# A change to a kernel

A Trainium2 kernel in Tile. Each change is traced through the code before it is run; then its result is given, and at the end why.

## The inputs

The reference program's inputs, by name, type and shape:

~~~text
x: float32 [8, 256, 512]
fside_S2_0: float32 [256]
ctx_2048: float32 [8, 256, 512]
mask_BxSx4224_bf0: bool [8, 256, 1056]
L0_attn_Wq: float32 [512, 512]
L0_attn_Wk: float32 [128, 512]
L0_attn_Wv: float32 [128, 512]
L0_attn_Wo: float32 [512, 512]
L0_attn_lambda_q1: float32 [16]
L0_attn_lambda_k1: float32 [16]
L0_attn_lambda_q2: float32 [16]
L0_attn_lambda_k2: float32 [16]
L0_attn_ln_w: float32 [32]
L0_xattn_k: float32 [32, 512]
L0_ffn_gate_up_proj: float32 [8, 704, 512]
L0_ffn_down_proj: float32 [8, 512, 352]
L0_ffn_router_w: float32 [8, 512]
L1_attn_w_qkv: float32 [1536, 512]
L1_attn_w_o: float32 [512, 512]
L1_xattn_wq: float32 [512, 512]
L1_xattn_wk: float32 [512, 512]
L1_xattn_wv: float32 [512, 512]
L1_xattn_wo: float32 [512, 512]
L1_ffn_W_gate: float32 [16, 512]
L1_ffn_W_qkv: float32 [1536, 512]
~~~

## The kernel

This version passes the check below. Parts that the changes do not touch are left out, as marked.

~~~python
import math
from bisect import insort
from contextlib import ExitStack
import concourse.bass as bass
import concourse.tile as tile
from concourse import mybir
from concourse._compat import with_exitstack
from concourse.masks import make_identity
F32 = mybir.dt.float32
BF16 = mybir.dt.bfloat16
AF = mybir.ActivationFunctionType
ALU = mybir.AluOpType
AX = mybir.AxisListType
PSUM = bass.MemoryType.PSUM
P = 128
B, S, D = 8, 256, 512
NT = B * S // P
TPG = 4
NG = NT // TPG
GT = TPG * P
KB = D // P
EPS = 1e-5
FAR = 1.0e30
H0, HD0 = 16, 16
LAMBDA_INIT = 0.8 - 0.6 * math.exp(-0.3 * 12)
H1, HD1 = 16, 32
NHEAD = 8
# ... lines 28 to 31 left out
NB = 2 * B * S // P + E - 1
NS = 2 * B * S // P + E // 2
ROWS = B * S + P
PH = NT // 2
NE = (PH * 2 * P - E * (P - 1) - 1) // P + 1
NKB = PH + H1 - 1
@with_exitstack
def decoder_kernel(ctx: ExitStack, tc: tile.TileContext, a: dict, out: bass.AP):
# ... lines 40 to 44 left out
    small = ctx.enter_context(tc.tile_pool(name="small", bufs=4))
    def x_tiles(pool):
        return [pool.tile([P, D], F32, tag=f"x{t}", name=f"x{t}") for t in range(NT)]
    rt = ctx.enter_context(tc.tile_pool(name="m_rt", bufs=1))
# ... lines 49 to 83 left out
    def evacuate(dst, src):
# ... lines 85 to 96 left out
    def load_w(slot, at, src, cols, behind=None):
        view = slot[:, at : at + KB * cols].rearrange("p (k c) -> p k c", k=KB)
        ins = nc.sync.dma_start(out=view, in_=src.rearrange("(k p) c -> p k c", p=P))
        if behind:
            wait_for(ins.ins, behind, "not among the tokens' transfers")
# ... lines 102 to 110 left out
    def norm_later(dst, src, later=lambda f: f()):
# ... lines 112 to 120 left out
    def transpose(psum, dst, src, tag="tr"):
# ... lines 122 to 128 left out
    MM, TR = 0.86, 0.45
    def product_steps(tile, lhsT, rhs, done):
        ps = []
        def step(k):
            if k == 0:
                ps.append(tile())
            nc.tensor.matmul(
                ps[0], lhsT=lhsT(k), rhs=rhs(k), start=(k == 0), stop=(k == KB - 1)
            )
            if k == KB - 1:
                done(ps[0])
        return [(MM, lambda k=k: step(k)) for k in range(KB)]
    def turned(pools, dst, src, tag="mm"):
# ... lines 142 to 145 left out
    def turned_group(work, pools, g, tag="xT"):
        xT = []
        def step(ti):
            if ti == 0:
                xT.append(work.tile([P, KB, GT], F32, tag=tag, name="xT", bufs=1))
            turned(pools, xT[0][:, :, ti * P : (ti + 1) * P], x[g * TPG + ti])
        return xT, [(0, [(TR, lambda ti=ti: step(ti))]) for ti in range(TPG)]
    def add_norm_later(work, t, ps, at):
        r = work.tile([P, D], F32, tag="row", name="res", bufs=3)
        nc.vector.tensor_tensor(r, ps, x[t], ALU.add)
        at(1, "mid", norm_later(x[t], r, lambda f: at(0, "end", f)))
    class Pipeline:
        def __init__(self):
            self.steps = []
# ... lines 160 to 169 left out
    def diff_attention():
# ... lines 171 to 194 left out
        for i in range(KB):
            dst = wq[:, :, i * P : (i + 1) * P].rearrange("p k (n d) -> p k n d", d=HD0)
# ... lines 197 to 202 left out
        half = const.tile([P, 2], F32, tag="half", name="half")
# ... lines 204 to 225 left out
        def prepare(work, pools, g, at, here):
# ... lines 227 to 229 left out
            xT, need = turned_group(work, pools, g)
            def values(ti, ps=[]):
                if ti == 0:
                    ps.append(pools.tile([P, TPG, P], F32, tag="mm", name="ps_v"))
# ... lines 234 to 250 left out
                        lambda: pools.tile([P, GT], F32, tag="mm", name="ps_k"),
# ... lines 252 to 283 left out
        def gather(work, pools, at, yT, n, c, o, r):
            k = c // 2 % 2 * 2 + c // 4
            y = yT[:, k, :]
            if c % 2 == 0:
                nc.vector.tensor_tensor(y, o, r, ALU.mult)
                return
            d = work.tile([P, S], F32, tag="second", name="second")
            nc.vector.scalar_tensor_tensor(d, o, nlam, r, ALU.mult, ALU.mult)
            nc.gpsimd.tensor_tensor(y, y, d, ALU.add)
            if n < B - 1:
                return
            sq = squares(n)[:, k, :]
            def sums():
                ps = pools.tile([P, 2, 4], F32, tag="mm", name="ps_ss")
                for i in range(2):
                    nc.tensor.matmul(
                        ps[:, i, :], lhsT=sq[:, i * P : (i + 1) * P], rhs=quad, start=True, stop=True
                    )
                rr = small.tile([P, 2 * 4], F32, tag="rr", name="rr")
                nc.vector.tensor_scalar(
                    rr, ps.rearrange("p i t -> p (i t)"), 1.0 / 32, EPS, ALU.mult, ALU.add
                )
                wide = work.tile([P, 2 * 4, 32], F32, tag="wide2", name="wide2")
                at(0, "end", lambda: nc.gpsimd.tensor_tensor(rr, rr, neg_half[:, :8], ALU.pow))
                at(1, "mid", lambda: nc.scalar.copy(wide, rr.unsqueeze(2).broadcast_to([P, 8, 32])))
                at(1, "fill", [(TR / 2, lambda: scale(wide))])
            def scale(wide):
                pt = pools.tile([P, 2, P], F32, tag="mm", name="pt_rr")
                for i in range(2):
                    nc.tensor.transpose(
                        pt[:, i, :], wide[:, 4 * i : 4 * i + 4, :].rearrange("p t d -> p (t d)"), ident
                    )
                nc.vector.tensor_tensor(y, y, pt.rearrange("p i q -> p (i q)"), ALU.mult)
                if k == 1:
                    last.extend(out_tile(work, pools, 2 * n + i, yT, at) for i in range(2))
                    for steps in last:
                        at(0, "fill", steps[: KB - 1])
                elif k == KB - 1:
                    for steps in last:
                        at(0, "fill", steps[KB - 1 :])
            at(1, "mid", lambda: nc.scalar.activation(sq, y, AF.Square))
            at(1, "fill", [(0.4, sums)])
# ... lines 326 to 339 left out
                ps = pools.tile([P, H0], F32, tag="mm", name="ps_ss")
# ... lines 341 to 357 left out
                pt = pools.tile([P, KB, P], F32, tag="mm", name="pt_rr")
# ... lines 359 to 366 left out
                at(1, "fill", out_tile(work, pools, t0 + i, yT, at))
# ... lines 368 to 373 left out
    def long_conv(router, load_experts, xh, ch, ps_t, meanwhile):
        skip = a["fside_S2_0"]
        with ExitStack() as st:
# ... lines 377 to 382 left out
            tokens = ctx_d.rearrange("p k (b i s) -> p k b i s", b=B, i=2)
# ... lines 384 to 386 left out
            def turn(t):
                transpose(ps_t, xh[t % 2][:, :, t // 2, :], x[t])
# ... lines 389 to 392 left out
            for h in range(NH):
# ... lines 394 to 400 left out
                kv = work.tile([P, KB, B, NHEAD, NHEAD], F32, tag="kv", name="kv")
# ... lines 402 to 446 left out
                if h == NH // 2 - 1:
                    tiles, choose, send, table = route(ps_t, xv, i)
# ... lines 449 to 458 left out
        at = pool.tile([P, m], F32, tag="fm_at", name="fm_at")
# ... lines 460 to 486 left out
    def experts(rt):
# ... lines 488 to 510 left out
        before = rt.tile([P, P], F32, tag="before", name="before")
# ... lines 512 to 515 left out
        slots = rt.tile([P, 2, NT], mybir.dt.int32, tag="slots", name="slots")
# ... lines 517 to 531 left out
        def router(work, rows_late):
# ... lines 533 to 536 left out
            nc.gpsimd.affine_select(
# ... lines 538 to 540 left out
                fill=0.0,
# ... lines 542 to 554 left out
            def route(ps_t, xv, half):
                tiles = list(range(half, NT, 2))
# ... lines 557 to 594 left out
                def choose():
# ... lines 596 to 616 left out
                def send():
                    ps = ps_t.tile(shape, F32, tag="tr", name="ps_pl")
                    nc.tensor.matmul(ps, lhsT=before, rhs=o, start=True, stop=False)
                    nc.tensor.matmul(ps, lhsT=ones, rhs=taken, start=False, stop=True)
                    place = rt.tile(shape, F32, tag="place", name="place", bufs=2)
                    nc.vector.tensor_tensor(
                        place, ps, base.unsqueeze(1).broadcast_to(shape), ALU.add
                    )
                    for j, oj in enumerate((o1, o2)):
                        nc.vector.tensor_tensor(oj, oj, place, ALU.mult)
                        sj = rt.tile([P, PH], F32, tag="sj", name="sj", bufs=2)
                        nc.vector.tensor_reduce(sj, oj, AX.X, ALU.add)
                        nc.vector.tensor_copy(slots[:, j, half:NT:2], sj)
                    why = "every token has its own slots"
                    for i, t in enumerate(tiles):
                        for j in range(2):
                            ins = nc.gpsimd.indirect_dma_start(
                                out=xs[:, :],
                                out_offset=bass.IndirectOffsetOnAxis(
                                    ap=slots[:, j, t : t + 1], axis=0
                                ),
                                in_=xn[i],
                                in_offset=None,
                            )
                            for group in ("dispatch0", "dispatch1"):
                                tc.declare_no_dep(ins.ins, group=group, reason=why)
                            tc.add_to_no_dep_group(f"dispatch{half}", ins.ins)
                            if half == 0:
                                sent.append(ins.ins.name)
# ... lines 646 to 657 left out
        def block_table(ps_t, counts, half):
# ... lines 659 to 689 left out
            end = t8("end")
# ... lines 691 to 695 left out
            first = t8("first")
# ... lines 697 to 708 left out
            row = rt.tile([P, NB], F32, tag="row", name="row_b")[:, :count]
# ... lines 710 to 740 left out
        def blocks(ps_t, buffers, late_tokens, meanwhile):
            with ExitStack() as st:
                late = st.enter_context(tc.tile_pool(name="m_dn", bufs=1, side="right", reuse_waits="tile"))
                work = st.enter_context(tc.tile_pool(name="m_work", bufs=2, side="right", reuse_waits="tile"))
                psum = st.enter_context(tc.tile_pool(name="m_ps", bufs=2, space=PSUM))
                xb, behind = {}, []
                why = "made on the chip by a minimum with the last one"
                def load(b):
                    half = int(b >= NE)
                    n = b - half * NE
                    e = nc.values_load(
                        tables["ex", half][0:1, n : n + 1],
                        engines=(mybir.EngineType.PE,),
                        min_val=0,
                        max_val=E - 1,
                        skip_runtime_bounds_check_because=why,
                    )
                    row = nc.values_load(
                        tables["row", half][0:1, n : n + 1],
                        engines=(mybir.EngineType.SP,),
                        min_val=0,
                        max_val=E * ROWS - P,
                        skip_runtime_bounds_check_because=why,
                    )
                    to = buffers[b % len(buffers)]
                    ins = nc.sync.dma_start(out=to, in_=xs[bass.ds(row, P), :])
                    if half == 0:
                        tc.declare_no_dep(
                            ins.ins,
                            group="dispatch1",
                            reason="all slots of these blocks are of tokens of the first half",
                        )
                        for name in sent:
                            wait_for(ins.ins, name, "the tokens of the first half")
                    xb[b] = e, row, to
# ... lines 776 to 785 left out
                xT = {}
                def turn(b):
                    xT[b] = work.tile([P, KB, P], F32, tag="xT", name="xT_b")
                    if b < NE:
                        turned(ps_t, xT[b], xb[b][2], "tr")
                    else:
                        transpose(ps_t, xT[b], xb[b][2])
                def gate_up(b):
                    e, row, _ = xb.pop(b)
# ... lines 795 to 808 left out
                def down(then=lambda: None):
                    b, e, row, h = behind.pop(0)
# ... lines 811 to 834 left out
                tiles, choose, send, table = late_tokens
# ... lines 836 to 841 left out
                ):
# ... lines 843 to 854 left out
                    down(lambda: turn(4))
                    send()
                    gate_up(4)
                    load(8)
                    down(lambda: turn(5))
                    table()
                    for b in range(5, NE):
                        if b == NE - 2:
                            load(NE)
                            load(NE + 1)
                        gate_up(b)
                        down(lambda: turn(b + 1))
                load(NE + 2)
                for b in range(NE, NS):
                    if b + 3 < NS:
                        load(b + 3)
                    gate_up(b)
                    stored = down(lambda: b + 1 < NS and turn(b + 1))
                    if b == NE + 9:
                        meanwhile(stored)
                while behind:
                    down()
                count = nc.values_load(
# ... lines 878 to 880 left out
                    skip_runtime_bounds_check_because="a count of blocks",
                )
                assert NB - NS <= len(buffers)
                with tc.If(count > NS - NE):
                    for b in range(NS, NB):
                        load(b)
                    for b in range(NS, NB):
                        turn(b)
# ... lines 889 to 891 left out
                    while behind:
                        down()
        def combine(t, buffers):
# ... lines 895 to 897 left out
            def load():
                nc.sync.dma_start(out=x[t], in_=xd[t])
                for j in range(2):
                    nc.gpsimd.indirect_dma_start(
                        out=y[j],
                        out_offset=None,
                        in_=ys[:, :],
                        in_offset=bass.IndirectOffsetOnAxis(ap=slots[:, j, t : t + 1], axis=0),
                    )
            def add(later=lambda f: f()):
# ... lines 908 to 911 left out
                norm.append(norm_later(x[t], x[t], later))
            return load, add, lambda: norm[0]()
        return clear_slots, load_experts, load_gu_last, router, blocks, combine, wide, (before, ones)
    def causal_attention(name, prepare, finish, upb=KB, gather=None):
# ... lines 916 to 921 left out
        with ExitStack() as st:
# ... lines 923 to 928 left out
            for i in range(2):
                neg.append(work.tile([P, 3, 4, upb], F32, tag=f"neg{i}", name="neg", bufs=1))
                n = work.tile([P, 2, 4, 32], BF16, tag=f"terms{i}", name="terms", bufs=1)
                nc.vector.memset(n, 0.0)
                terms.append(n)
# ... lines 934 to 941 left out
            def maxima(u):
                g, b, c = unit(u)
                q, k, _ = groups[g]
                ps = ps_sc.tile([P, 4, D], F32, tag="sc", name="ps_q")
                block = ps[:, :, : 3 * P].rearrange("p s (j k) -> p s j k", j=3)
                for j, (i, keys) in enumerate(((0, 0), (1, 1), (1, 0))):
                    for s in range(4):
                        rows = slice(32 * s, 32 * s + 32)
                        nc.tensor.matmul(
                            block[:, s, j, :],
                            lhsT=q(rows, c, b * S + i * P, P),
                            rhs=k(rows, c, b * S + keys * P, P),
# ... lines 954 to 956 left out
                d = work.tile([P, 3, 4, P], F32, tag="rows", name="rows", bufs=1 if name == "s" else 2)
                nc.scalar.copy(d.rearrange("p j s k -> p s j k"), block)
                rows = d[:, 0:2].rearrange("p j s k -> p (j s) k")
                nc.gpsimd.affine_select(
                    out=rows,
                    in_=rows,
                    compare_op=ALU.is_ge,
                    fill=-FAR,
# ... lines 965 to 982 left out
            def turn(n):
                ps = pools.tile([P, 2, P], F32, tag="mm", name="ps_n")
                for i in range(2):
                    for s in range(4):
                        nc.tensor.matmul(
                            ps[32 * s : 32 * s + 32, i, :],
                            lhsT=terms[n % 2][:, i, s, :],
                            rhs=ident_b,
                            start=True,
                            stop=True,
                        )
                negT[n] = work.tile([P, S], BF16, tag="negT", name="negT")
                nc.scalar.copy(negT[n], ps.rearrange("p i c -> p (i c)"))
            def weights(u):
                g, b, c = unit(u)
                q, k, _ = groups[g]
                ps = ps_sc.tile([P, 4, D], F32, tag="sc", name="ps_k")
                block = ps[:, :, : 3 * P].rearrange("p s (j q) -> p s j q", j=3)
                for j in range(2):
                    at = 1 if j else slice(0, 3, 2)
                    for s in range(4):
                        rows = slice(32 * s, 32 * s + 32)
                        nc.tensor.matmul(
                            block[:, s, at, :],
                            lhsT=k(rows, c, b * S + j * P, P),
                            rhs=q(rows, c, b * S + j * P, P * (2 - j)),
# ... lines 1009 to 1011 left out
                    for s in range(4):
                        rows = slice(32 * s, 32 * s + 32)
                        nc.tensor.matmul(
                            block[:, s, at, :],
                            lhsT=take[rows, c : c + 1].broadcast_to([32, P]),
                            rhs=negT[u // upb][rows, j * P :],
# ... lines 1018 to 1022 left out
                nc.gpsimd.affine_select(
# ... lines 1024 to 1026 left out
                    fill=0.0,
# ... lines 1028 to 1033 left out
            def products(u):
                g, b, c = unit(u)
                v = groups[g][2]
                p = pT.pop(u)
# ... lines 1038 to 1051 left out
                first = p[:, 0:3:2] if late else p[:, 0:4:3]
                for j in range(2 if late else 1):
                    for s in range(4):
                        nc.tensor.matmul(
                            ps[32 * s : 32 * s + 32, 1, j * P :],
                            lhsT=ones_v,
                            rhs=p[:, 1, s, :] if j else first[:, :, s, :],
# ... lines 1059 to 1065 left out
                if gather:
                    gather(work, pools, at, yT[u // upb], u // upb, c, ps[:, 0, :], r)
# ... lines 1068 to 1070 left out
            units = upg * NG
# ... lines 1072 to 1076 left out
            due = [0]
            def at(slots, place, f):
                if place == "due":
                    at(slots, "start", lambda: insort(queue, f, key=lambda piece: piece[0]))
                elif place == "fill":
                    after.append((now[0] + slots, f))
                    after.sort(key=lambda piece: piece[0])
                else:
                    events.setdefault((now[0] + slots, place), []).append(f)
            def happen(place):
                for f in events.pop((now[0], place), []):
                    f()
            def fill(budget):
                while budget > 0.3:
                    if not current:
                        if after and after[0][0] <= now[0]:
                            due[0] = units + 99
                            current.extend(after.pop(0)[1])
                        elif queue:
                            due[0], steps = queue.pop(0)
                            current.extend(steps)
                        else:
                            return 0.0
                    c, f = current.pop(0)
# ... lines 1101 to 1103 left out
            def begin(g):
                pieces, *groups[g] = prepare(work, pools, g, at, now[0])
                queue.extend((upg * g + slot, steps) for slot, steps in pieces)
                assert queue == sorted(queue, key=lambda piece: piece[0])
            def need(slot):
                spent = 0.0
                while (current and due[0] <= slot) or (queue and queue[0][0] <= slot):
                    while current:
                        c, f = current.pop(0)
                        f()
                        spent += c
                    if queue and queue[0][0] <= slot:
                        due[0], steps = queue.pop(0)
                        current.extend(steps)
                return spent
            def pressure(u):
                total = most = 0.0
                begun = [(due[0], current)] if current and due[0] < units + 99 else []
                for slot, steps in begun + queue:
                    total += sum(c for c, _ in steps)
                    most = max(most, total / max(1, slot - u))
                return most
            def sums(u):
                nonlocal per_batch
                if lag <= u < units + lag:
                    products(u - lag)
                    if (u - lag) % upb == upb - 1:
                        n = (u - lag) // upb
                        per_batch = finish(work, pools, 2 * n, yT.pop(n), at)
            begin(0)
            need(0)
            per_batch = 0.0
            left = 0.0
            for u in range(units + lag + 2):
# ... lines 1138 to 1140 left out
                if u < units:
# ... lines 1142 to 1145 left out
                    left = fill(left + short)
                    sums(u)
                    happen("mid")
                    if u >= wait:
                        weights(u - wait)
                    if u % upg == upb and u // upg + 1 < NG:
                        begin(u // upg + 1)
                    left = fill(left + rate - short - MM) - need(u + 1)
                    if u and u % upb == 0:
                        turn(u // upb - 1)
                    left = fill(left + MM)
# ... lines 1157 to 1159 left out
                else:
                    if u < units + wait:
                        weights(u - wait)
                    sums(u)
                    happen("mid")
                    left = fill(left + rate) - need(u + 1)
                    if u == units:
                        turn(B - 1)
                happen("end")
            while after or current or events:
                now[0] += 1
                happen("start")
                happen("mid")
                fill(9.0)
                happen("end")
    def feature_block(pools, r, xT, w, at, c, scale=1.0):
        cs = slice(at + c * P, at + (c + 1) * P)
        return product_steps(
            lambda: pools.tile([P, GT], F32, tag="mm", name="ps_f"),
            lambda k: w[:, k, cs],
            lambda k: xT[0][:, k, :],
            lambda ps: nc.scalar.mul(r[:, c, :], ps, scale),
        )
    def token_block(pools, xT, w, at, ti, done):
        return product_steps(
            lambda: pools.tile([P, D], F32, tag="mm", name="ps_t"),
            lambda k: xT[0][:, k, ti * P : (ti + 1) * P],
# ... lines 1187 to 1191 left out
            lambda: pools.tile([P, D], F32, tag="mm", name="ps_o"),
# ... lines 1193 to 1200 left out
    def self_attention(wqkv, wo, arrive):
        for steps in zip(*[arrive(t) for t in range(TPG)]):
            for f in steps:
                f()
        def prepare(work, pools, g, at, here):
            qT = work.tile([P, KB, GT], F32, tag="qT", name="qT")
            kT = work.tile([P, KB, GT], F32, tag="kT", name="kT")
            v = work.tile([P, TPG, D], F32, tag="v", name="v_s")
            xT, need = turned_group(work, pools, g)
            for c in range(KB):
                need.append((c, feature_block(pools, qT, xT, wqkv, 0, c, HD1**-0.5)))
                need.append((c, feature_block(pools, kT, xT, wqkv, D, c)))
            if g + 1 < NG:
                for ti in range(TPG):
                    load, add, norm = arrive((g + 1) * TPG + ti)
                    first = max(0, 2 * KB * g - 1 + ti)
                    at(first - here, "end", load)
                    at(first - here + 1, "mid", lambda add=add: add(lambda f: at(0, "end", f)))
                    at(first - here + 2, "mid", norm)
            for ti in range(TPG):
                need.append(
                    (
                        5 + ti // 2 * (4 if g == NG - 1 else 2),
                        token_block(
                            pools, xT, wqkv, 2 * D, ti,
                            lambda ps, ti=ti: nc.scalar.copy(v[:, ti, :], ps),
# ... lines 1227 to 1229 left out
            return (
                need,
                lambda rows, c, at, n: qT[rows, c, at : at + n],
                lambda rows, c, at, n: kT[rows, c, at : at + n],
                lambda k, h: v[:, k, 32 * h : 32 * h + 32],
            )
        def finish(work, pools, t0, yT, at):
            for i in range(2):
                done = lambda ps, t=t0 + i: add_norm_later(work, t, ps, at)
                at(1, "fill", out_block(pools, yT, i, wo, done))
            return 2 * KB * MM
        causal_attention("s", prepare, finish)
    def cross_weights(w):
        return [
            load_w(w, i * D * KB, a[f"L1_xattn_{n}"], D)
            for i, n in enumerate(("wq", "wk", "wv", "wo"))
        ]
    def quadrants(m):
        return [[m[:, 2 * j : 2 * j + 2, i * S : (i + 1) * S] for j in range(2)] for i in range(2)]
    def seven_weights(work, w, eng):
        (a11, a12), (a21, a22) = quadrants(w)
# ... lines 1251 to 1253 left out
        eng.tensor_tensor(sums[2], a12, sums[1], ALU.subtract)
        eng.tensor_tensor(a21, a11, a21, ALU.subtract)
        return a11, a12, sums[1], a21, a22, sums[0], sums[2]
    def seven_tokens(work, xT):
        (b11, b21), (b12, b22) = quadrants(xT)
        t = work.tile([P, 3, 2, S], F32, tag="ts", name="ts", bufs=1)
        nc.vector.tensor_tensor(t[:, 0], b12, b11, ALU.subtract)
        nc.vector.tensor_tensor(t[:, 1], b22, t[:, 0], ALU.subtract)
# ... lines 1262 to 1268 stand in the diff
            for i in range(2):
                project(
                    ps[:, i, :],
                    lambda k: rows[n][:, k, i * P : (i + 1) * P],
# ... lines 1273 to 1278 stand in the diff
        p1, u2 = part("p1"), part("u2")
        add = lambda out, ps, other: nc.vector.tensor_tensor(out, ps, other, ALU.add)
        nc.scalar.copy(p1, product(0))
        add(dst(0, 0), product(1), p1)
        add(u2, product(2), p1)
        u3 = part("p1")
        add(u3, product(3), u2)
        add(dst(1, 0), product(4), u3)
        ps = product(5)
        add(dst(1, 1), ps, u3)
        add(u2, ps, u2)
        add(dst(0, 1), product(6), u2)
    def cross_attention(wq, wk, wv, wo, half):
        scale = D**-0.5
        def batch(work, pools, ps_s, n, qT, kT, v, cx, ctxT):
            q0 = n % 2 * S
            sc, sm = [], []
            def scores():
                for i in range(2):
                    ps = ps_s.tile([P, 2 * S], F32, tag="sc", name="ps_x")
# ... lines 1299 to 1304 left out
                    sc.append(work.tile([P, 2 * S], F32, tag="sc", name="sc_x"))
                    sm.append(small.tile([P, 1], F32, tag="xsm", name="xsm"))
                    nc.scalar.activation(sc[i], ps, AF.Exp, bias=mx, scale=scale, accum_out=sm[i])
                    nc.vector.reciprocal(sm[i], sm[i])
            def products():
# ... lines 1310 to 1312 left out
                yT.append(work.tile([P, KB, S], F32, tag="yT", name="yT_x", bufs=1))
                for f in range(0, KB, 2):
                    po = pools.tile([P, 2, S], F32, tag="pv", name="po_x", bufs=2)
                    for i in range(2):
                        cols = slice((f + i) * P, (f + i + 1) * P)
                        project(
                            po[:, i, :],
                            lambda k: cx[:, k, cols] if k < 2 else v[:, q0 // P + k - 2, cols],
                            lambda k: pT[:, k, :],
                        )
                    nc.scalar.copy(yT[0][:, f : f + 2, :], po)
            def out():
                for i in range(2):
                    ps = pools.tile([P, D], F32, tag="mm", name="ps_o")
                    project(
# ... lines 1328 to 1334 stand in the diff
            return scores, products, out
        with ExitStack() as st:
            work = st.enter_context(tc.tile_pool(name="x_work", bufs=2))
            pools = st.enter_context(tc.tile_pool(name="x_ps", bufs=4, space=PSUM))
            ps_s = st.enter_context(tc.tile_pool(name="x_pss", bufs=2, space=PSUM))
            wq7 = seven_weights(work, wq, nc.vector)
            wk7 = seven_weights(work, wk, nc.gpsimd)
            wv7 = seven_weights(work, wv, nc.gpsimd)
            pipe = Pipeline()
            for g in range(NG):
                ctxs = []
                for n in range(2 * g, 2 * g + 2):
                    cx = work.tile([P, 2, D], F32, tag="cx", name="cx_x")
                    nc.sync.dma_start(out=cx, in_=cin[:, 2 * n : 2 * n + 2, :])
                    ctxT = work.tile([P, KB, S], F32, tag="ctxT", name="ctxT_x")
                    nc.sync.dma_start(out=ctxT, in_=ctx_d[:, :, n * S : (n + 1) * S])
                    ctxs.append((cx, ctxT))
                xT = work.tile([P, KB, GT], F32, tag="xT", name="xT", bufs=1)
                for ti in range(TPG):
                    transpose(pools, xT[:, :, ti * P : (ti + 1) * P], x[g * TPG + ti], "mm")
# ... lines 1355 to 1369 stand in the diff
                        transpose(pools, xt, x[(g - 1) * TPG + ti], "mm")
                        half.gate(pools, (g - 1) * TPG + ti, lambda k: xt[:, k, :])
                if g == NG - 2:
# ... lines 1373 to 1386 stand in the diff
    def routed_weights(w):
        return load_w(w, 0, a["L1_ffn_W_qkv"], 3 * D), load_w(
# ... lines 1389 to 1396 stand in the diff
            self.top = pool.tile([P, PH], F32, tag=f"top{first}", name="top")
# ... lines 1398 to 1403 stand in the diff
            ps = pools.tile([P, H1], F32, tag="mm", name="ps_g")
            project(ps, xT, lambda k: self.wg[:, k, :])
            nc.vector.tensor_copy(self.logits[:, t - self.first, :], ps)
        def choose(self):
            self.ind = self.tile([PH, H1], "ind")
            softmax_small(self.pool, self.logits, H1)
            first_max(self.pool, self.logits, H1, idx_h, self.top, self.ind)
            self.taken = self.tile([PH, H1], "taken_h")
            nc.vector.memset(self.taken[:, 0, :], 0.0)
            for i in range(1, PH):
# ... lines 1414 to 1417 left out
            nc.vector.tensor_tensor(
                self.all, self.taken[:, PH - 1, :], self.ind[:, PH - 1, :], ALU.add
            )
        def places(self, pools):
            ps = pools.tile([P, PH + 1, H1], F32, tag="mm", name="ps_pl")
            nc.tensor.matmul(ps[:, PH, :], lhsT=self.ones, rhs=self.all, start=True, stop=True)
            nc.tensor.matmul(ps[:, :PH, :], lhsT=self.before, rhs=self.ind, start=True, stop=False)
            nc.tensor.matmul(ps[:, :PH, :], lhsT=self.ones, rhs=self.taken, start=False, stop=True)
            shape = [P, H1, PH]
            c = self.tile([NKB, H1], "c_h").rearrange("p b h -> p (b h)")[:, : H1 * PH].rearrange("p (m n) -> p m n", n=PH)
            n = self.tile([H1], "n_h")
            nc.vector.tensor_copy(n, ps[:, PH, :])
# ... lines 1430 to 1438 left out
            c = self.tile([NKB, H1], "c_h").rearrange("p b h -> p (b h)")[:, : H1 * H1].rearrange("p (m n) -> p m n", n=H1)
            nc.vector.tensor_tensor(c, nb.unsqueeze(1).broadcast_to(shape), upto, ALU.mult)
            end = self.tile([H1], "end_h")
            nc.vector.tensor_reduce(end, c, AX.X, ALU.add)
            base = self.tile([H1], "base_h")
            nc.vector.tensor_tensor(base, end, nb, ALU.subtract)
            nc.vector.tensor_scalar(base, base, float(P), None, ALU.mult)
            place = self.tile([PH, H1], "place_h")
            nc.vector.tensor_tensor(
                place, ps[:, :PH, :], base.unsqueeze(1).broadcast_to([P, PH, H1]), ALU.add
            )
            nc.vector.tensor_tensor(place, place, self.ind, ALU.mult)
            slot = self.tile([PH], "slot_h")
            nc.vector.tensor_reduce(slot, place, AX.X, ALU.add)
            nc.vector.tensor_copy(self.slots, slot)
            shape = [P, NKB, H1]
            c = self.tile([NKB, H1], "c_h").rearrange("p b h -> p (b h)")[:, : NKB * H1].rearrange("p (m n) -> p m n", n=H1)
            nc.vector.tensor_tensor(
                c,
                end.unsqueeze(1).broadcast_to(shape),
# ... lines 1459 to 1461 left out
            ex = self.tile([NKB], "ex_h")
# ... lines 1463 to 1465 left out
        def send(self, tiles):
            for i in tiles:
                ins = nc.gpsimd.indirect_dma_start(
                    out=xs[:, :],
                    out_offset=bass.IndirectOffsetOnAxis(ap=self.slots[:, i : i + 1], axis=0),
                    in_=x[self.first + i],
                    in_offset=None,
                )
# ... lines 1474 to 1500 stand in the diff
                    min_val=0,
                    max_val=H1 - 1,
                    skip_runtime_bounds_check_because="made on the chip by a minimum with the last one",
                )
                if b % 8 == 0:
                    out.append(pools.tile([P, 8, 2, HD1], F32, tag="mm", name="ps_kv"))
                xT_b = xT.pop(b)
                for k in range(KB):
                    nc.tensor.matmul(
                        out[-1][:, b % 8],
                        lhsT=xT_b[:, k, :],
                        rhs=self.w[:, k, bass.ds(e, 1)],
                        start=(k == 0),
                        stop=(k == KB - 1),
                    )
                n = b % 8 + 1
                if n == 8 or b == NKB - 1:
                    y = work.tile([P, 8, 2 * HD1], F32, tag="sc", name="kv_b")
# ... lines 1519 to 1546 stand in the diff
                pt = pools.tile([P, TPG, P], F32, tag="mm", name="pt_k")
                for ti in range(TPG):
                    nc.tensor.transpose(
                        pt[:, ti, :], k4[:, ti].rearrange("p r d -> p (r d)"), ident
                    )
                nc.scalar.copy(kT, pt.rearrange("p t q -> p (t q)"))
            if g < 2:
                xT, need = turned_group(work, pools, g)
            else:
                xT, need = late[g], []
            need.append((0, feature_block(pools, qT, xT, wqkv, 0, 0, HD1**-0.5)))
            keys = [(TR, keys_turned)]
            if g < 2:
                need.append((0, keys))
            else:
                at(2 * KB * g - 1 - here, "due", (2 * KB * g, keys))
            for c in range(1, KB):
# ... lines 1564 to 1586 stand in the diff
                lambda rows, c, at, n: qT[rows, c, at : at + n],
                lambda rows, c, at, n: kT[rows, at : at + n],
                lambda k, h: v[:, k, :],
            )
        late = {}
        def finish(work, pools, t0, yT, at):
            def out(i):
                t = t0 + i
                ps = pools.tile([P, KB, P], F32, tag="mm", name="ps_y")
# ... lines 1596 to 1598 left out
                at(1, "mid", lambda: nc.sync.dma_start(out=xout[:, t, :], in_=x[t]))
            for i in range(2):
                at(1, "fill", [(TR, lambda i=i: out(i))])
            return 2 * TR
        causal_attention("r", prepare, finish)
    clear_slots, load_experts, load_gu_last, router, blocks, combine, wide, counting = experts(rt)
    diff_attention()
    with ExitStack() as st_self:
        half = B * P * KB
# ... lines 1608 to 1611 left out
        with ExitStack() as st_blocks:
# ... lines 1613 to 1615 left out
            first = pool.tile([P, 2 * half], F32, tag="first", name="first_h")
            ps_t = st_blocks.enter_context(tc.tile_pool(name="c_pst", bufs=2, space=PSUM))
            parts = [
                [m[:, i * half : (i + 1) * half].rearrange("p (k b s) -> p k b s", k=KB, b=B) for m in (first, w)]
                for i in range(2)
            ]
            ends = [first[:, i * half : (i + 1) * half] for i in range(2)]
# ... lines 1623 to 1631 left out
            blocks(
# ... lines 1633 to 1638 left out
        x[:] = x_tiles(ctx.enter_context(tc.tile_pool(name="xb", bufs=1)))
# ... lines 1640 to 1643 left out
        def arrive(t):
            load, add, norm = combine(t, w_x)
            def last():
                norm()
                if t == NT - 1:
                    w_cross.extend(cross_weights(w_x))
            return load, add, last
        self_attention(*w_self, arrive)
    with ExitStack() as st:
        pool = st.enter_context(tc.tile_pool(name="w_routed", bufs=1, side="right"))
        w_routed = routed_weights(pool.tile([P, 6400], F32, tag="w", name="w_l1f"))
        pool = st.enter_context(tc.tile_pool(name="h_rt", bufs=1, side="right"))
        idx_h = index_row(pool, H1, "idx_h")
        full_h = pool.tile([P, PH], F32, tag="full_h", name="full_h")
        blk_h = pool.tile([P, NKB], F32, tag="blk_h", name="blk_h")
        for row, step in ((full_h, P), (blk_h, 1)):
            nc.gpsimd.iota(
                row,
                pattern=[[step, row.shape[-1]]],
# ... lines 1663 to 1666 left out
        upto = pool.tile([P, H1, H1], F32, tag="upto", name="upto")
        nc.gpsimd.memset(upto, 1.0)
        nc.gpsimd.affine_select(
            out=upto,
            in_=upto,
            compare_op=ALU.is_ge,
            fill=0.0,
            base=0,
# ... lines 1675 to 1685 stand in the diff
    "ctx_2048",
    "L0_attn_lambda_q1",
    "L0_attn_lambda_k1",
    "L0_attn_lambda_q2",
    "L0_attn_lambda_k2",
    "L0_attn_ln_w",
]
_TRANSPOSED = [
# ... lines 1694 to 1729 left out
~~~

## The check

Each version is built for the chip and then run in the instruction-level simulator with its race detector on. The run must end, and the outputs must be finite and agree with the reference within bounds. A version can fail by a data race, a semaphore race, a deadlock, NaN or inf, wrong values, a read of memory that it has not written, or a refusal by the build. The simulator fills memory that was never written with NaN and refuses most reads of bytes that still belong to an earlier tile. Tile gives a tile its slot at its first write; tiles of one tag take their slots in the order in which the code first writes them, while other ready work may be reordered; a deadlock over slots is found when the kernel is built.

## Change 1, to the kernel above

~~~diff
--- before.py
+++ after.py
@@ -1262,7 +1262,7 @@
         nc.gpsimd.tensor_tensor(b12, b22, b12, ALU.subtract)
         nc.vector.tensor_tensor(t[:, 2], b21, t[:, 1], ALU.subtract)
         return b11, b21, t[:, 1], b12, t[:, 2], t[:, 0], b22
-    def seven_products(work, pools, weights, tokens, dst, token_major=False):
+    def seven_products(work, pools, weights, tokens, dst, token_major=False, between=lambda: None):
         def product(n):
             ps = pools.tile([P, 2, S], F32, tag="mm", name="ps_7")
             rows, cols = (tokens, weights) if token_major else (weights, tokens)
@@ -1273,6 +1273,7 @@
                     lambda k: cols[n][:, k, :],
                     n=2,
                 )
+            between()
             return ps
         def part(name):
             return work.tile([P, 2, S], F32, tag=name, name=name, bufs=1)
@@ -1328,7 +1329,7 @@
                         ps, lambda k: yT[0][:, k, i * P : (i + 1) * P], lambda k: wo[:, k, :]
                     )
                     t = 2 * n + i
-                    r = work.tile([P, D], F32, tag="row", name="res", bufs=3)
+                    r = work.tile([P, D], F32, tag="row", name="res")
                     nc.vector.scalar_tensor_tensor(r, ps, sm[i], x[t], ALU.mult, ALU.add)
                     layernorm(x[t], r)
             yT = []
@@ -1355,15 +1356,17 @@
                 x7 = seven_tokens(work, xT)
                 qT = work.tile([P, KB, GT], F32, tag="qT", name="qT", bufs=1)
                 q = quadrants(qT)
-                seven_products(work, pools, wq7, x7, lambda i, l: q[l][i])
+                steps = []
+                if g == NG - 1:
+                    steps = half.blocks(work, pools, evacuate, 2)
+                def between():
+                    if steps:
+                        steps.pop(0)()
+                seven_products(work, pools, wq7, x7, lambda i, l: q[l][i], between=between)
                 pipe.flush()
-                if g == NG - 1:
-                    steps = half.blocks(work, pools, evacuate)
-                    for f in steps[: NKB // 2]:
-                        f()
                 kT = work.tile([P, KB, GT], F32, tag="kT", name="kT", bufs=1)
                 k = quadrants(kT)
-                seven_products(work, pools, wk7, x7, lambda i, l: k[l][i])
+                seven_products(work, pools, wk7, x7, lambda i, l: k[l][i], between=between)
                 if 0 < g < NG - 1:
                     for ti in range(TPG):
                         xt = work.tile([P, KB, P], F32, tag="xT_b", name="xT_g")
@@ -1373,14 +1376,14 @@
                     half.choose()
                     half.places(pools)
                     half.send(range(PH))
+                v = work.tile([P, TPG, D], F32, tag="v", name="v_x", bufs=1)
+                vq = quadrants(v)
+                seven_products(work, pools, wv7, x7, lambda i, l: vq[i][l], True, between)
                 if g == NG - 1:
-                    for f in steps[NKB // 2 :]:
-                        f()
+                    while steps:
+                        between()
                     for t in range(PH):
                         half.gather(t)
-                v = work.tile([P, TPG, D], F32, tag="v", name="v_x", bufs=1)
-                vq = quadrants(v)
-                seven_products(work, pools, wv7, x7, lambda i, l: vq[i][l], True)
                 for n, (cx, ctxT) in zip(range(2 * g, 2 * g + 2), ctxs):
                     pipe.push(*batch(work, pools, ps_s, n, qT, kT, v, cx, ctxT))
             pipe.flush()
@@ -1389,8 +1392,8 @@
             w, 3 * D * KB, a["L1_ffn_W_gate"], H1
         )
     class Heads:
-        def __init__(self, pool, counting, wqkv, wg, first, kv):
-            self.pool, self.first, self.kv, self.wg = pool, first, kv, wg
+        def __init__(self, pool, counting, wqkv, wg, first):
+            self.pool, self.first, self.wg = pool, first, wg
             self.before, self.ones = counting
             self.w = wqkv[:, :, D:].rearrange("p k (a h d) -> p k h a d", a=2, d=HD1)
             self.logits = pool.tile([P, PH, H1], F32, tag="logits", name="logits")
@@ -1398,6 +1401,8 @@
             self.slots = pool.tile([P, PH], mybir.dt.int32, tag=f"slots{first}", name="slots_h")
             self.heads = pool.tile([P, NKB], mybir.dt.int32, tag=f"heads{first}", name="i_head")
             self.rows = kv_d[first // PH]
+        def rows_for(self, pool):
+            self.kv = pool.tile([P, PH, 2 * HD1], F32, tag="kv", name="kv_t", bufs=1)
         def tile(self, shape, name):
             return self.pool.tile([P, *shape], F32, tag=name, name=name)
         def gate(self, pools, t, xT):
@@ -1474,27 +1479,29 @@
                 if self.first == 0:
                     tc.declare_no_dep(ins.ins, group="heads", reason="every token has its own slot")
                     tc.add_to_no_dep_group("heads", ins.ins)
-        def blocks(self, work, pools, copy):
+        def blocks(self, work, pools, copy, ahead=5):
             xb, xT, out = {}, {}, []
             def load(b):
                 if b < NKB:
-                    xb[b] = work.tile([P, D], F32, tag="row", name="xb_h", bufs=3)
+                    xb[b] = work.tile([P, D], F32, tag="xb_h", name="xb_h", bufs=ahead)
                     nc.sync.dma_start(out=xb[b], in_=xs[b * P : (b + 1) * P, :])
             def turn(b):
                 if b < NKB:
                     pt = pools.tile([P, KB, P], F32, tag="mm", name="pt_h")
                     for k in range(KB):
                         nc.tensor.transpose(pt[:, k, :], xb[b][:, k * P : (k + 1) * P], ident)
-                    xT[b] = work.tile([P, KB, P], F32, tag="xT_b", name="xT_h")
+                    xT[b] = work.tile([P, KB, P], F32, tag="xT_b", name="xT_h", bufs=min(3, ahead))
                     copy(xT[b], pt)
                     del xb[b]
-                    load(b + 3)
+                    load(b + ahead)
             def step(b):
-                if b == 0:
-                    for i in range(3):
-                        load(i)
-                    turn(0)
-                turn(b + 1)
+                if b < 0:
+                    if b == -2:
+                        for i in range(ahead):
+                            load(i)
+                    turn(b + 2)
+                    return
+                turn(b + 2)
                 e = nc.values_load(
                     self.heads[0:1, b : b + 1],
                     engines=(mybir.EngineType.PE,),
@@ -1519,28 +1526,28 @@
                     copy(y[:, :n], out.pop()[:, :n].rearrange("p b a d -> p b (a d)"))
                     rows = self.rows[(b + 1 - n) * P : (b + 1) * P, :]
                     nc.sync.dma_start(out=rows.rearrange("(b p) c -> p b c", p=P), in_=y[:, :n])
-            return [lambda b=b: step(b) for b in range(NKB)]
+            return [lambda b=b: step(b) for b in range(-2, NKB)]
         def gather(self, t):
             i = t - self.first
             nc.gpsimd.indirect_dma_start(
-                out=self.kv[:, t, :],
+                out=self.kv[:, i, :],
                 out_offset=None,
                 in_=self.rows[:, :],
                 in_offset=bass.IndirectOffsetOnAxis(ap=self.slots[:, i : i + 1], axis=0),
             )
-    def routed_attention(wqkv, wg, halves, kv):
+    def routed_attention(wqkv, wg, halves):
         def prepare(work, pools, g, at, here):
             qT = work.tile([P, KB, GT], F32, tag="qT", name="qT")
             kT = work.tile([P, GT], F32, tag="kT1", name="kT1")
             v = work.tile([P, TPG, HD1], F32, tag="v1", name="v1_r")
-            tiles = slice(g * TPG, (g + 1) * TPG)
+            tiles = slice(g % 2 * TPG, (g % 2 + 1) * TPG)
             half = halves[g // 2]
             def keys_turned():
-                rows = kv[:, tiles, :]
+                rows = half.kv[:, tiles, :]
                 k4 = work.tile([P, TPG, 4, HD1], F32, tag="k4", name="k4")
                 shape = [P, TPG, 4, HD1]
                 nc.scalar.copy(k4, rows[:, :, :HD1].unsqueeze(2).broadcast_to(shape))
-                top = half.top[:, g % 2 * TPG : (g % 2 + 1) * TPG]
+                top = half.top[:, tiles]
                 nc.vector.tensor_tensor(
                     v, rows[:, :, HD1:], top.unsqueeze(2).broadcast_to([P, TPG, HD1]), ALU.mult
                 )
@@ -1564,23 +1571,23 @@
                 need.append((c, feature_block(pools, qT, xT, wqkv, 0, c, HD1**-0.5)))
             if g == 0:
                 other = halves[1]
+                other.rows_for(work)
                 for n in range(2, NG):
                     late[n], turns = turned_group(work, pools, n, f"xT{n}")
                     for ti, (_, steps) in enumerate(turns):
                         t = n * TPG + ti
                         tokens = lambda k, n=n, ti=ti: late[n][0][:, k, ti * P : (ti + 1) * P]
                         gate = lambda t=t, tokens=tokens: other.gate(pools, t, tokens)
-                        need.append((n + ti // 2, steps + [(0.2, gate)]))
-                at(4, "mid", other.choose)
-                at(5, "fill", [(0.4, lambda: other.places(pools))])
+                        need.append((n - 1 + ti // 2, steps + [(0.9, gate)]))
+                at(3, "mid", other.choose)
+                at(4, "fill", [(0.4, lambda: other.places(pools))])
                 for i in range(PH):
-                    at(6 + i // 2, ("mid", "end")[i % 2], lambda i=i: other.send([i]))
+                    at(5 + i // 3, ("start", "mid", "end")[i % 3], lambda i=i: other.send([i]))
                 steps = other.blocks(work, pools, nc.scalar.copy)
-                for i in range(4):
-                    piece = [(1.0, f) for f in steps[NKB * i // 4 : NKB * (i + 1) // 4]]
-                    at(10, "due", (11 + i, piece))
+                for i, f in enumerate(steps):
+                    at(8, "due", (9 + i * 5 // len(steps), [(1.3 if i > 1 else TR, f)]))
                 for i in range(PH):
-                    at(14 + i // TPG, "end", lambda i=i: other.gather(PH + i))
+                    at(13 + i // 2, ("mid", "end")[i % 2], lambda i=i: other.gather(PH + i))
             need.sort(key=lambda piece: piece[0])
             return (
                 need,
@@ -1675,11 +1682,11 @@
             pattern=[[1, H1], [-1, H1]],
             channel_multiplier=0,
         )
-        kv = pool.tile([P, NT, 2 * HD1], F32, tag="kv", name="kv_t")
-        halves = [Heads(pool, counting, *w_routed, i * PH, kv) for i in range(2)]
+        halves = [Heads(pool, counting, *w_routed, i * PH) for i in range(2)]
+        halves[0].rows_for(pool)
         cross_attention(*w_cross, halves[0])
         st_cross.close()
-        routed_attention(*w_routed, halves, kv)
+        routed_attention(*w_routed, halves)
 _AS_IS = [
     "x",
     "fside_S2_0",
~~~

### Trace

1. The diff in order:
- `seven_products`: calls `between()` after each product's matmuls, 7 times a call, with `ps_7` (x_ps, tag "mm", 4 buffers) not yet evacuated.
- cross `res`: tag "row" goes from 3 buffers to the pool's 2.
- last group of `cross_attention`: the block steps are spread over the q, k and v products; v is made before the gathers.
- `Heads`: the `kv` tile becomes one [P, 8, 64] tile per half, made by `rows_for`.
- `blocks`: tag "xb_h" with `ahead` buffers, "xT_b" with `min(3, ahead)`, `turn` two blocks ahead, 25 steps from -2.
- `gather` and `keys_turned`: index within the half.
- `routed_attention`: gates, choice, places, sends, steps and the first gathers move earlier.
- main body: constructors and calls follow.

2. Step count. NKB = 8 + 16 - 1 = 23, so `range(-2, NKB)` gives 25 steps. At g = 3 the q products take b = -2..4, the k products 5..11, the v products 12..18, and `while steps` takes 19..22. For g < 3 the list is empty. Every `between` call is immediate, so late binding of `steps` does no harm. `True, between` match the last two parameters in order.

3. Could a block be turned without its load? Cross, `ahead` = 2: step -2 loads 0 and 1, turns 0, loads 2; step -1 turns 1, loads 3; step 0 turns 2, loads 4. Step 20 turns 22; steps 21 and 22 turn nothing. Every `xb[b]` exists at its turn, and load b+2 reuses a slot whose transposes are already written in the code. Routed, `ahead` = 5: 0..4 are loaded at once, and turn(0) loads 5. This closes.

4. Could "xT_b" deadlock with two slots? In step 0, `turn(2)` writes `xT[2]` while `xT[0]` and `xT[1]` are both unread: three tiles, two slots. The copy must follow block 0's matmuls, which stand later in the code. Those matmuls read `xT[0]` and `self.w` and write `ps_kv`; none needs `xT[2]`. On PE the transposes into `pt_h` precede them and need only "mm". So the copy waits, block 0 runs as other ready work, `xT[0]` is released, and the copy goes. The same holds at b = 10 (`xT[12]` waits for `xT[10]`) and b = 20. The wait chain is a line and has no return edge, provided "mm" gives space.

5. "mm" in cross at that moment: `ps_7` one bank, `pt_h` one (4·128·4 = 2048 bytes), `ps_kv` one (8·2·32·4 = 2048 bytes). Three of four. First-write order is `ps_7`, `pt_h`, `ps_kv`. `pipe.flush()` comes after b = 4 with `ps_kv` open; its printed `ps_o` tiles come one at a time. Flush's lines and those of the score transposes are left out, but three further slots remain.

6. Do open accumulation groups disturb each other? The Trainium skill's PSUM page says a first matmul clears written bits over its whole bank. `ps_7` and `ps_kv` occupy different banks, and inside `ps_kv` the eight four-matmul groups follow one another, each finished before the next starts. Data of finished groups stays, so this holds.

7. "sc" in x_work: `kv_b` is first written at b = 7, 15, 22, that is in the k products, in the v products and in the closing loop, all after the flush and before the next push. "p1" and "u2" keep their order, since `between` touches neither. "v" is still written after the flush.

8. Data of half 0: `send` at g = 2 precedes the loads at g = 3; `heads` is read after `places`; gathers follow the `while` loop, so all three row stores precede them. `gather(t)` writes `kv[:, t]` for t = 0..7, within 8. For g = 0, 1 `tiles` reads 0:4 and 4:8 of half 0. `rows_for(pool)` runs before either. No index is outside.

9. Routed calendar: upb = 4, eight units a group, so groups begin at u = 0, 4, 12, 20. Gates are due at n - 1 + ti // 2: 1, 1, 2, 2 and 2, 2, 3, 3. `need(3)` at the end of u = 2 emits all of them; `choose` is at 3 mid. `places` is a fill from 4; the first `send` is at 5 start, the last (i = 7) at 7 mid. Steps enter at 8 start.

10. Is `places` certain to be emitted before the send at 5? Nothing forces a fill piece: `need` empties only `current` and `queue`. At u = 4 the queue is empty of group 0 and `after` goes first when `current` is empty, so any call with a budget above 0.3 emits it. The calls get `short`, `rate - short - MM` and a last `MM` = 0.86. If `rate` is at least about 0.3 in all, one of them suffices. The lines that set `rate` and `short` are left out; a rate near zero would let sends read unwritten `slots`. This stays open as a residue, not a shown fault.

11. Steps due 9 + i // 5: 9..13, five each. At 8 start they are inserted among group 1's remaining 8..11; `insort` keeps order, so the assertion at u = 12 sees values up to 13 followed by 16 and above. `need(13)` at u = 12 emits the last step. Gathers begin at 13 mid, after the stores.

12. Consumers: group 2's keys enter at start of 15 and need gathers 0..3, emitted at 13 and 14. Group 3's keys enter at 23 and need gathers 4..7, emitted at 15 and 16. `other.rows_for(work)` runs in the first `prepare`, before both; half 1's keys read `half.kv` of the same tile.

13. Routed "mm": blocks can now interleave with group 1's features. `ps_kv`, a half-done `ps_f` and `ps_n` may be live together. The remaining `ps_f` matmuls need no new slot. "xT_b" has three slots there for b, b+1, b+2. No cycle appears.

14. Space: cross gains 4 KiB for "xb_h", loses 2 KiB of "row", and the h_rt pool loses 2 KiB. Routed gains about 12 KiB net ("xb_h" 10 beside "row", which stays for `res`, "xT_b" 6 against 4, kv moved). The total cannot be formed from the printed lines.

15. Weighing: no printed line gives a certain fault. The riskiest new access is the send at 5 start reading `slots`; what closes it on the printed lines is `if after and after[0][0] <= now[0]` with an empty queue at u = 4, subject to an unseen rate. Behind it come the unformed space total and the two-slot "xT_b", whose wait is a line without a cycle. The forecast is a pass.

Verdict before the run: it passes the check (chance of passing: 77 in 100).

### Result

The version passed the check. It also gave the right result on a Trainium2 chip.

## Why change 1 passed

A near version deadlocked:

~~~text
DeadlockException: Deadlock detected!
Tile res_13305 (needed by I-13306, InstTensorScalarPtr from kernel.py::1333) is waiting for a slot of tag 'row' of pool 'x_work' (bufs=3); all of that tag's slots are held by xb_h_13211, xb_h_13233, xb_h_13256.
Tile ps_o_13345 (needed by I-13346, InstMatmult from kernel.py::128) is waiting for a slot of tag 'mm' of pool 'x_ps' (bufs=4); all of that tag's slots are held by ps_kv_13170, ps_o_13300, ps_o_13315, ps_o_13330.
Tile ps_x_13785 (needed by I-13786, InstMatmult from kernel.py::128) is waiting for a slot of tag 'sc' of pool 'x_pss' (bufs=2); all of that tag's slots are held by ps_x_13753, ps_x_13769.
[cut]
~~~

From that version to this one (the hunks that bear on the fault; 6 others are left out):

~~~diff
--- before.py
+++ after.py
@@ -1330,5 +1330,5 @@
                     )
                     t = 2 * n + i
-                    r = work.tile([P, D], F32, tag="row", name="res", bufs=3)
+                    r = work.tile([P, D], F32, tag="row", name="res")
                     nc.vector.scalar_tensor_tensor(r, ps, sm[i], x[t], ALU.mult, ALU.add)
                     layernorm(x[t], r)
@@ -1359,5 +1359,5 @@
                 steps = []
                 if g == NG - 1:
-                    steps = half.blocks(work, pools, evacuate, "row", 3)
+                    steps = half.blocks(work, pools, evacuate, 2)
                 def between():
                     if steps:
@@ -1478,9 +1480,9 @@
                     tc.declare_no_dep(ins.ins, group="heads", reason="every token has its own slot")
                     tc.add_to_no_dep_group("heads", ins.ins)
-        def blocks(self, work, pools, copy, tag="xb_h", ahead=5):
+        def blocks(self, work, pools, copy, ahead=5):
             xb, xT, out = {}, {}, []
             def load(b):
                 if b < NKB:
-                    xb[b] = work.tile([P, D], F32, tag=tag, name="xb_h", bufs=ahead)
+                    xb[b] = work.tile([P, D], F32, tag="xb_h", name="xb_h", bufs=ahead)
                     nc.sync.dma_start(out=xb[b], in_=xs[b * P : (b + 1) * P, :])
             def turn(b):
~~~

The easiest place to break was `pipe.flush()` with block steps in flight. Seven `between` calls in the q products run b = -2..4 first, so loaded blocks stay unturned across the flush, which writes `res` tiles.

The line that keeps this right is `tag="xb_h", name="xb_h", bufs=ahead`, with `ahead` 2 at the cross call. Blocks 5 and 6 are turned, 7 and 8 hold only their own slots, and `res` rotates in "row" alone.

The near version passed `"row", 3`. Recounted, its steps up to b = 4 leave blocks 7, 8 and 9 loaded; these are likely the three `xb_h` tiles that the message names as holding every "row" slot. `res` waits for them. Their transposes come in the k products after the flush and need "mm", whose slots are held by one `ps_kv` and three `ps_o`, with a fourth `ps_o` waiting; the `ps_o` are read by the blocked `res` and by the `res` behind it. That closes the cycle. The `ps_x` entry is likely a follower.

The kernel before the change also shared "row" between `res` and `xb_h`. It was safe because its first steps began after the flush and no `res` was written until all blocks were done.

The rule is the stated one on slots, in first-write order, plus the message.

The trace in hindsight. Steps 3 and 4 came nearest: the blocks' own slots are reused in order, and the two-slot "xT_b" wait is a line. No step tested why `res` and `xb_h` stopped sharing "row", the real risk; step 1 only notes the tag and the counts, and step 14 the bytes.

Step 5 is false: "its printed `ps_o` tiles come one at a time". The near run held three with a fourth waiting.

Step 11 is false: "group 1's remaining 8..11". `need(8)` at u = 7 has already emitted the pieces due at 8, so at most 9..11 remain.

Step 10 is false where it lists the budgets: "The calls get `short`, `rate - short - MM` and a last `MM`". Each printed call also adds `left`, from which `- need(u + 1)` takes the cost of forced pieces, so a bound on `rate` alone does not show that `places` is emitted at u = 4.

Steps 5, 10 and 14 rested on left-out lines. The pass settles, for the check, the "mm" slots, the send at 5 after `places`, and the space. Step 15 ranked the send first; it held.

To carry over. When block steps are spread around a flush that writes tiles of its own, list which loaded tiles stay unread across it, and check that no tile written in the flush shares their tag while their readers come later and need a PSUM tag the flush can fill.
